# A change to a kernel

A Trainium2 kernel in raw Bass. Each change is traced through the code before it is run; then its result is given, and at the end why.

## The inputs

The reference program's inputs, by name, type and shape:

~~~text
x: float32 [6250, 128]
src: int32 [100000]
dst: int32 [100000]
edge_type_4: int32 [100000]
edge_type_64: int32 [100000]
edge_weight1: float32 [100000, 1]
L0_gnn_W1: float32 [4, 256, 128]
L0_gnn_b1: float32 [4, 128]
L0_gnn_W2: float32 [4, 128, 128]
L0_gnn_b2: float32 [4, 128]
L0_gnn_attn_w: float32 [4, 256]
L0_gnn_attn_b: float32 [4]
L0_gnn_w_ih: float32 [384, 128]
L0_gnn_w_hh: float32 [384, 128]
L0_gnn_b_ih: float32 [384]
L0_gnn_b_hh: float32 [384]
L0_gnn_ln_gamma: float32 [128]
L0_gnn_ln_beta: float32 [128]
L1_gnn_high_atts: float32 [1, 128]
L1_gnn_diff_atts: float32 [1, 128]
L2_gnn_weight: float32 [8, 128, 128]
L2_gnn_w_comp: float32 [64, 8]
L2_gnn_h_bias: float32 [128]
L2_gnn_loop_weight: float32 [128, 128]
L3_gnn_W1: float32 [128, 128]
L3_gnn_b1: float32 [128]
L3_gnn_W2: float32 [128, 128]
L3_gnn_b2: float32 [128]
L3_gnn_W3: float32 [128, 128]
L3_gnn_b3: float32 [128]
~~~

## The kernel

This version passes the check below. Parts that the changes do not touch are left out, as marked.

~~~python
import numpy as np
import concourse.bass as bass
from concourse import mybir
from contextlib import ExitStack
F32 = mybir.dt.float32
BF16 = mybir.dt.bfloat16
I32 = mybir.dt.int32
ALU = mybir.AluOpType
ACT = mybir.ActivationFunctionType
AX = mybir.AxisListType.X
ds = bass.ds
P = 128
N, E, H = 6250, 100000, 128
TYPES, RELS, BASES = 4, 64, 8
EPS = 1e-5
ALPHA = 0.5
LOWEST = -1e30
NW = -(-N // P) + 1
NP = NW * P
LASTW, LASTN = N // P, N % P
EC = -(-E // P)
LAST_EC = E - (P - 1) * EC
SPARE = EC - LAST_EC
G, R, R1 = 4, 4, 8
R3 = 8
R0 = 8
STEP = 32
TILES = -(-(-(-E // P) + NW) // STEP) * STEP
GROUPS = TILES // G
TP = TILES + STEP
SLOTS = P * TILES
BUCKETS = TYPES * NW
REAL = TYPES * (NW - 1)
CHUNK = REAL // 2
VG = -(-(TILES + (TYPES - 1) * (NW - 1)) // G)
VT = VG * G
COLS = 4
KG = -(-EC // COLS)
BATCH = 4
PF, SF = 6, 2
F_SRC, F_SRCT, F_KEYB, F_KEY, F_REL, F_WEIGHT = range(6)
SW = H + 2
HW = H + 4
LAG0 = 3
REG_DVE, REG_PE, REG_SP = 32, 64, 96
def bcast_mid(ap, n):
    return ap.unsqueeze(1).to_broadcast([ap.shape[0], n, ap.shape[1]])
def bcast_last(ap, n):
    return ap.unsqueeze(2).to_broadcast([ap.shape[0], ap.shape[1], n])
class Scope:
    def __init__(self, nc, name):
        self.nc, self.name, self.ctx, self.work, self.sems = nc, name, ExitStack(), ExitStack(), []
    def __enter__(self):
        self.ctx.__enter__()
        return self
    def __exit__(self, *a):
        self.work.close()
        if self.sems and a[0] is None:
            with self.nc.Block() as block:
                @block.sync
                def _(sp):
                    for semaphore in self.sems:
                        sp.sem_clear(semaphore)
        return self.ctx.__exit__(*a)
    def sb(self, name, shape, dt=F32):
        return self.ctx.enter_context(self.nc.sbuf_tensor(f"{self.name}_{name}", shape, dt))
    def ps(self, name, shape, dt=F32):
        return self.ctx.enter_context(self.nc.psum_tensor(f"{self.name}_{name}", shape, dt))
    def sem(self, name):
        self.sems.append(self.ctx.enter_context(self.nc.semaphore(f"{self.name}_{name}")))
        return self.sems[-1]
    def block(self):
        return self.work.enter_context(self.nc.Block())
def chained(engine, semaphore):
    count = [0]
    def link(instruction):
        count[0] += 1
        instruction.then_inc(semaphore, 1)
        engine.wait_ge(semaphore, count[0])
    return link
def wait(engine, semaphore, value):
    if not isinstance(value, int) or value > 0:
        engine.wait_ge(semaphore, value)
def for_windows(engine, body):
    for z in range(2):
        body(z, z, True)
    with engine.Fori(1, NW // 2) as i:
        for z in range(2):
            body(2 * i + z, z, False)
def for_groups(engine, stages, ring=R, groups=GROUPS):
    lags = [lag for lag, _ in stages]
    iters = groups // ring
    def step(k, i, r):
        for lag, stage in stages:
            g = k - lag
            if not isinstance(g, int) or 0 <= g < groups:
                stage(g, (r - lag) % ring, i + (r - lag) // ring)
    for k in range(min(0, *lags, 0), ring):
        step(k, k // ring, k % ring)
    with engine.Fori(1, iters - 1) as i:
        for r in range(ring):
            step(ring * i + r, i, r)
# ... lines 103 to 116 stand in the diff
    def bring(w, z, first):
        wait(pool, q["turned"], w - 1)
        pool.sem_inc(q["turns"], 1)
        for whole, staged in parts:
            last = pool.tensor_copy(staged[:, z, :], flat(whole[:, ds(w, 1), :]))
        last.then_inc(q["brought"], 1)
    for_windows(pool, bring)
def for_steps(engine, stages):
    for_groups(engine, stages, 2, NW)
def norm_vector(v, link, q, X, Y, tmp, st, n, relu=True):
    link(v.tensor_reduce(st[:, 0, :], X[:, :, :], AX, ALU.add))
    link(v.tensor_scalar(st[:, 0, :], st[:, 0, :], 1.0 / H, None, ALU.mult))
    v.tensor_tensor(Y[:, :, :], X[:, :, :], bcast_last(st[:, 0, :], H), ALU.subtract).then_inc(q["centred"], 1)
    v.wait_ge(q["squared"], 2 * n + 1)
    link(v.tensor_reduce(st[:, 1, :], tmp[:, :, :], AX, ALU.add))
    v.tensor_scalar(st[:, 1, :], st[:, 1, :], 1.0 / H, EPS, ALU.mult, ALU.add).then_inc(q["centred"], 1)
    v.wait_ge(q["squared"], 2 * n + 2)
    link(v.reciprocal(st[:, 1, :], st[:, 2, :]))
    link(v.tensor_tensor(Y[:, :, :], Y[:, :, :], bcast_last(st[:, 1, :], H), ALU.mult))
    if relu:
        link(v.tensor_scalar(Y[:, :, :], Y[:, :, :], 0.0, None, ALU.max))
def norm_scalar(act, q, Y, tmp, st, n):
    act.wait_ge(q["centred"], 2 * n + 1)
    act.activation(tmp[:, :, :], Y[:, :, :], ACT.Square).then_inc(q["squared"], 1)
    act.wait_ge(q["centred"], 2 * n + 2)
    act.activation(st[:, 2, :], st[:, 1, :], ACT.Sqrt).then_inc(q["squared"], 1)
def load_nodes(sp, X, x, loaded):
    sp.dma_start(X[:, 0:LASTW, :], x[0:LASTW * P, :].rearrange("(w p) h -> p w h", p=P)).then_inc(loaded, 16)
    sp.dma_start(X[0:LASTN, LASTW, :], x[LASTW * P:N, :]).then_inc(loaded, 16)
class Ranking:
    def __init__(self, s, K, name, n, ring, bucket, slot, psum, total, moves, place):
        self.K, self.n, self.ring, self.bucket, self.slot, self.psum = K, n, ring, bucket, slot, psum
        self.total, self.moves = total, moves
        self.per = 512 // n if n > 128 else COLS
        self.next, self.part = place(n).bitcast(I32), place(n).bitcast(I32)
        self.pieces = place(n).bitcast(BF16).rearrange("p (z n) -> p z n", z=2)
        self.hot, self.used, self.summed, self.moved, self.based, self.ranked, self.picked = (
            s.sem(f"{name}_{x}") for x in ("hot", "used", "summed", "moved", "based", "ranked", "picked"))
    def columns(self, k):
        return range(COLS * k, min(COLS * (k + 1), EC))
    def hot_of(self, i, j, count=1):
        return self.ring[:, i % 4, j * self.n:(j + count) * self.n]
    def hots(self, v, i):
        wait(v, self.used, i - 3)
        wait(v, self.picked, i - KG - 3)
        for j, c in enumerate(self.columns(i % KG)):
            o = v.tensor_scalar(self.hot_of(i, j), self.K["iota_b"][:, 0:self.n], self.bucket[:, c:c + 1], None, ALU.is_equal)
        o.then_inc(self.hot, 1)
    def count_hots(self, v):
        for k in range(KG):
            self.hots(v, k)
        v.wait_ge(self.used, KG)
    def count(self, pe):
        for k in range(KG):
            pe.wait_ge(self.hot, k + 1)
            n = len(self.columns(k))
            for j in range(n):
                m = pe.matmul(self.total, self.K["ones_b"][:, :], self.hot_of(k, j), start=(k == 0 and j == 0), stop=(k == KG - 1 and j == n - 1))
            m.then_inc(self.used, 1)
    def rank(self, pe):
        def group_sum(k):
            pe.wait_ge(self.hot, KG + k + 1)
            wait(pe, self.moved, k - 1)
# ... lines 180 to 213 left out
    def pick(self, v, link, rows):
# ... lines 215 to 217 left out
        for k in range(KG):
# ... lines 219 to 228 left out
            if k % BATCH == BATCH - 1 or k == KG - 1:
                v.wait_ge(self.picked, k + 1)
                rows(COLS * (k // BATCH) * BATCH, min(COLS * (k + 1), EC))
def prologue(nc, A, D, K, region):
    with Scope(nc, "pro") as s:
# ... lines 234 to 239 left out
        src, dst, typ, rel = (view(EC).bitcast(I32) for _ in range(4))
        weight, bucket_d, slot_d = view(EC), view(EC), view(EC)
# ... lines 242 to 245 left out
        wini, keyi, keyi_s = (view(EC).bitcast(I32) for _ in range(3))
# ... lines 247 to 262 left out
        wa, wb = (after_norm(TYPES * SW).rearrange("p (t c) -> p t c", c=SW) for _ in range(2))
        bias = after_norm(TYPES * SW)[0:1, :].rearrange("p (t c) -> p t c", c=SW)
        after_norm(2 * TP - 3 * TYPES * SW)
        hot_s = after_norm(4 * COLS * NW // 2).bitcast(BF16).rearrange("p (z c) -> p z c", z=4)
        tcol_s, passed_s = (flat_x[0:NW, n * TP:(n + 1) * TP] for n in range(2))
        assert 2 * TP <= late[0]
        bucket_s, slot_s = after_norm(EC), after_norm(EC)
        oa = after_norm(2 * TYPES * SW).rearrange("p (z c) -> p z c", z=2)
        hs, hT = (after_norm(2 * P).rearrange("p (z c) -> p z c", z=2) for _ in range(2))
        payd = K["slots"][:, 0:EC, :]
        pays = K["pays"]
        row_d, row_s = s.sb("row_d", [P, EC], I32), K["row_s"]
        spare_d, spare = s.sb("spare_d", [P, SPARE]), s.sb("spare", [P, SPARE])
        rowi, tilei = s.sb("rowi", [P, COLS * BATCH], I32), s.sb("tilei", [P, COLS * BATCH], I32)
        rowf, tilef = s.sb("rowf", [P, COLS * BATCH]), s.sb("tilef", [P, COLS * BATCH])
        cols = s.sb("cols", [P, 8])
        nti, nt, end, off = s.sb("nti", [P, NW], I32), s.sb("nt", [P, NW]), s.sb("end", [P, NW]), s.sb("off", [P, NW])
        st = s.sb("st", [P, 3, NW])
        masks = s.sb("masks_f", [P, 4])
        K["masks"] = s.sb("masks", [P, 1], I32)
        K.update({n: s.sb(n, [P, P], BF16) for n in ("ones_b", "before_b", "rest_b")})
        bank = s.ps("bank", [P, 8, 512])
        names = ("memset", "iota", "made", "cleared", "loaded_d", "loaded_r", "patterned", "zeroed", "keys", "paid", "paid_s", "rows_d", "rows_s",
                 "dve", "pool", "cols", "passed", "table", "tabled", "ends", "x_cleared", "x_loaded", "centred", "squared", "normed",
                 "w_cleared", "w_loaded", "turned", "copied", "pa_done", "pb_done", "pa_out", "pb_out", "brought", "slots_in")
        q = {n: s.sem(n) for n in names}
        stored_a = [s.sem(f"stored_a{z}") for z in range(2)]
        D_ = Ranking(s, K, "d", BUCKETS, hot_d, bucket_d, slot_d, [[bank[:, 2 * z + h, :] for h in range(2)] for z in range(2)],
                     bank[:, 5, 0:BUCKETS], [bank[:, 4 + 2 * z, 0:BUCKETS] for z in range(2)], view)
        S_ = Ranking(s, K, "s", NW, hot_s, bucket_s, slot_s, [[bank[:, 4 + z, :]] for z in range(2)],
                     bank[:, 0, 0:NW], [bank[:, 1 + z, 0:NW] for z in range(2)], after_norm)
        X, hid = K["x"], K["h"]
        half = TYPES * SW // 2
        ptr, pa, pb = bank[:, 6:8, :], bank[:, 0:2, :], bank[:, 2:4, :]
        taba = D["tab_src"].rearrange("(w p t) c -> w p (t c)", p=P, t=TYPES)
        block = s.block()
        def edge_array(engine, t, a, semaphore):
            for p0, p1 in ((0, 112), (112, P - 1)):
                engine.dma_start(t[p0:p1, :], a[p0 * EC:p1 * EC].rearrange("(p c) -> p c", c=EC)).then_inc(semaphore, 16)
            engine.dma_start(t[P - 1:P, 0:LAST_EC], a[(P - 1) * EC:E].rearrange("(p c) -> p c", p=1)).then_inc(semaphore, 16)
        @block.sync
        def _(sp):
            sp.wait_ge(q["cleared"], 1)
            edge_array(sp, dst, A["dst"], q["loaded_d"])
            edge_array(sp, src, A["src"], q["loaded_r"])
            edge_array(sp, rel, A["edge_type_64"], q["loaded_r"])
            sp.wait_ge(q["patterned"], 1)
            sp.dma_start(D["slots_d"][0:SLOTS, :].rearrange("(p t) f -> p (t f)", t=TILES), zero).then_inc(q["zeroed"], 16)
            sp.wait_ge(q["patterned"], 2)
            sp.dma_start(D["slots_s"][0:SLOTS, :].rearrange("(p t) f -> p (t f)", t=TILES), zero_s).then_inc(q["zeroed"], 16)
            sp.wait_ge(q["x_cleared"], 1)
            load_nodes(sp, X, A["x"], q["x_loaded"])
            sp.wait_ge(q["w_cleared"], 1)
            for t in range(TYPES):
                sp.dma_start(wa[:, t, 0:H], A["L0_gnn_W1"][t, 0:H, :]).then_inc(q["w_loaded"], 16)
                sp.dma_start(wb[:, t, 0:H], A["L0_gnn_W1"][t, H:2 * H, :]).then_inc(q["w_loaded"], 16)
                sp.dma_start(wa[:, t, H:H + 1], A["L0_gnn_attn_w"][t, 0:H].rearrange("(p a) -> p a", a=1)).then_inc(q["w_loaded"], 16)
                sp.dma_start(wb[:, t, H:H + 1], A["L0_gnn_attn_w"][t, H:2 * H].rearrange("(p a) -> p a", a=1)).then_inc(q["w_loaded"], 16)
            sp.dma_start(bias[0:1, :, 0:H], A["L0_gnn_b1"].rearrange("(a t) h -> a t h", a=1)).then_inc(q["w_loaded"], 16)
            sp.dma_start(bias[0:1, :, H], A["L0_gnn_attn_b"].rearrange("(a t) -> a t", a=1), allow_slow_non_contiguous=True).then_inc(q["w_loaded"], 16)
            for w in range(NW):
                sp.wait_ge(q["pa_out"], w + 1)
                sp.dma_start(taba[w, :, :], oa[:, w % 2, :]).then_inc(stored_a[w % 2], 16)
# ... lines 326 to 332 stand in the diff
        def _(pool):
            link = chained(pool, q["pool"])
            pool.iota(K["iota"][:, :], [[1, K["iota"].shape[1]]], base=0, channel_multiplier=0,
                      allow_small_or_imprecise_dtypes=True).then_inc(q["iota"], 1)
            pool.iota(K["pid"][:, :], [[0, 1]], base=0, channel_multiplier=1,
                      allow_small_or_imprecise_dtypes=True).then_inc(q["iota"], 1)
            z = zero.rearrange("p (t f) -> p t f", f=PF)
            link(pool.memset(zero, 0.0))
            pool.memset(z[:, :, F_KEYB:F_KEY + 1], -1.0).then_inc(q["patterned"], 1)
            link(pool.memset(zero_s, 0.0))
            pool.memset(zero_s.rearrange("p (t f) -> p t f", f=SF)[:, :, 1:2], -1.0).then_inc(q["patterned"], 1)
            pool.iota(spare[:, :], [[P, SPARE]], base=SLOTS + P - 1, channel_multiplier=0,
                      allow_small_or_imprecise_dtypes=True).then_inc(q["iota"], 1)
            pool.iota(c3, [[TYPES - 1, NW], [1, TYPES]], base=1, channel_multiplier=0,
                      allow_small_or_imprecise_dtypes=True).then_inc(q["iota"], 1)
            pool.iota(tcol, [[1, VT]], base=0, channel_multiplier=0, allow_small_or_imprecise_dtypes=True).then_inc(q["iota"], 1)
            pool.iota(tlast, [[G, GROUPS]], base=G - 1, channel_multiplier=0,
                      allow_small_or_imprecise_dtypes=True).then_inc(q["iota"], 1)
            pool.wait_ge(q["zeroed"], 32)
            pool.wait_ge(q["paid"], 3)
# ... lines 353 to 360 stand in the diff
            edge_array(act, typ, A["edge_type_4"], q["loaded_d"])
            edge_array(act, weight, A["edge_weight1"].rearrange("e a -> (e a)"), q["loaded_r"])
            act.wait_ge(q["loaded_r"], 16 * 9)
            act.activation(payd[:, :, F_SRC].bitcast(I32), src, ACT.Copy)
            act.activation(payd[:, :, F_REL], rel, ACT.Copy)
            act.activation(payd[:, :, F_WEIGHT], weight, ACT.Copy)
            act.wait_ge(q["keys"], 1)
            act.activation(payd[:, :, F_KEY], keyi, ACT.Copy).then_inc(q["paid"], 1)
            act.activation(pays[:, :, 0].bitcast(I32), dst, ACT.Copy)
            act.wait_ge(q["keys"], 2)
            act.activation(pays[:, :, 1], keyi_s, ACT.Copy).then_inc(q["paid_s"], 1)
            act.wait_ge(q["zeroed"], 32)
            norm_scalar(act, q, hid, tmp, st, 0)
            act.wait_ge(q["normed"], 1)
            def bring(w, z, turn):
                wait(act, q["turned"], w - 1)
                act.activation(hs[:, z, :], flat(hid[:, ds(w, 1), :]), ACT.Copy).then_inc(q["brought"], 1)
            def evacuate(w, z, turn):
                act.wait_ge(q["turned"], w + 1)
                wait(act, q["pb_done"], w - 1)
                act.activation(hT[:, z, :], ptr[:, z, 0:P], ACT.Copy).then_inc(q["copied"], 1)
                act.wait_ge(q["pa_done"], w + 1)
                if not isinstance(w, int) or w > 1:
                    act.wait_ge(stored_a[z], (w - z) * 8)
                act.activation(oa[:, z, :].rearrange("p (a c) -> p a c", a=2), pa[:, :, 0:half], ACT.Copy).then_inc(q["pa_out"], 1)
            for_steps(act, [(0, bring), (1, evacuate)])
        @block.vector
        def _(v):
            link = chained(v, q["dve"])
            for t, value in ((src, NP), (dst, NP), (typ, 0), (rel, 0)):
                v.memset(t[:, LAST_EC:EC], value)
            link(v.memset(weight[:, LAST_EC:EC], 0.0))
            v.nop().then_inc(q["cleared"], 1)
            v.memset(X[:, LASTW:NW, :], 0.0).then_inc(q["x_cleared"], 1)
            v.memset(K["ones"][:, :], 1.0)
            v.memset(K["ones_b"][:, :], 1.0)
            v.wait_ge(q["iota"], 2)
            link(v.tensor_scalar(K["ident"][:, :], K["iota"][:, 0:P], K["pid"][:, 0:1], None, ALU.is_equal))
            v.tensor_scalar(masks[:, 0:1], K["pid"][:, 0:1], 0.0, 63.0, ALU.is_equal, ALU.mult)
            v.tensor_scalar(masks[:, 1:2], K["pid"][:, 0:1], 1.0, 63.0 * 64, ALU.is_equal, ALU.mult)
            link(v.tensor_scalar(masks[:, 2:3], K["pid"][:, 0:1], 2.0, 63.0 * 64 * 64, ALU.is_equal, ALU.mult))
            link(v.tensor_reduce(masks[:, 3:4], masks[:, 0:3], AX, ALU.add))
            v.tensor_copy(K["masks"][:, :], masks[:, 3:4])
            v.tensor_copy(K["ident_b"][:, :], K["ident"][:, :])
            v.tensor_scalar(K["before_b"][:, :], K["iota"][:, 0:P], K["pid"][:, 0:1], None, ALU.is_gt)
            v.tensor_scalar(K["rest_b"][:, :], K["iota"][:, 0:P], K["pid"][:, 0:1], None, ALU.is_le)
            link(v.tensor_copy(K["iota_b"][:, :], K["iota"][:, 0:BUCKETS]))
            v.wait_ge(q["loaded_d"], 16 * 6)
            v.tensor_scalar(wini, dst, 7, None, ALU.logical_shift_right)
            link(v.tensor_scalar(keyi, dst, P - 1, None, ALU.bitwise_and))
            v.nop().then_inc(q["keys"], 1)
            link(v.scalar_tensor_tensor(bucket_d, wini, float(TYPES), typ, ALU.mult, ALU.add))
            D_.count_hots(v)
            v.wait_ge(q["iota"], 6)
            link(v.tensor_copy(total, D_.total))
            by_type = total.rearrange("p (w t) -> p w t", t=TYPES)
            link(v.tensor_reduce(ntd, by_type, AX, ALU.add))
            link(v.tensor_scalar(nti[:, :], ntd, float(P - 1), None, ALU.add))
            link(v.tensor_scalar(nti[:, :], nti[:, :], 7, None, ALU.logical_shift_right))
            link(v.tensor_scalar(ntd, nti[:, :], 1.0, None, ALU.max))
            link(v.tensor_tensor_scan(endd, ntd, K["ones"][:, 0:NW], 0.0, ALU.add, ALU.mult))
            link(v.tensor_tensor(offd, endd, ntd, ALU.subtract))
            starts = first.rearrange("p (w t) -> p w t", t=TYPES)
# ... lines 424 to 428 left out
            v.scalar_tensor_tensor(payd[:, :, F_SRCT].bitcast(I32), src, float(TYPES), typ, ALU.mult, ALU.add).then_inc(q["paid"], 1)
            v.scalar_tensor_tensor(payd[:, :, F_KEYB], bucket_d, float(P), keyi, ALU.mult, ALU.add).then_inc(q["paid"], 1)
            link(v.tensor_scalar(spare_d[:, :], wini[:, LAST_EC:EC], float(NW), None, ALU.is_equal))
            link(v.tensor_tensor(spare_d[:, :], spare_d[:, :], spare[:, :], ALU.mult))
            def rows_of(slot, row, done):
                def rows(c0, c1):
# ... lines 435 to 444 left out
                    v.scalar_tensor_tensor(row[:, c0:c1], rowf[:, 0:n], float(TILES), tilef[:, 0:n], ALU.mult, ALU.add).then_inc(done, 1)
# ... lines 446 to 484 left out
            v.tensor_scalar(pairs_of(REG_PE, 2 * G + 1)[:, :, 0:G], fours(inti, REG_PE), R0 * G - 1, None, ALU.bitwise_and)
# ... lines 486 to 566 left out
            for_windows(pe, products)
            pe.wait_ge(q["pa_out"], NW)
            pe.wait_ge(q["pb_out"], NW)
            S_.count(pe)
            S_.rank(pe)
            pe.wait_ge(q["ends"], 2)
            pe.matmul(bank[0:NW, 7, 0:1], end[0:1, :], K["ones"][0:1, 0:1], start=True, stop=True).then_inc(q["cols"], 1)
            pe.wait_ge(q["passed"], 2)
            for h in range(2):
                m = pe.matmul(bank[0:1, 6 + h, 0:TP // 2], K["ones"][0:NW, 0:1], passed_s[:, h * (TP // 2):(h + 1) * (TP // 2)], start=True, stop=True)
            m.then_inc(q["table"], 1)
def load_windows_of(nc, K, side, g, before=0):
    if isinstance(g, int):
        first = max(G * g - before, 0)
        at = slice(first, G * (g + 1))
    else:
        at = ds(g * G - before, G + before)
    _, windows = nc.values_load_multi_w_load_instructions(
        K["tile_win"][0:1, side, at], engines=[mybir.EngineType.DVE], min_val=0, max_val=NW - 1,
        skip_runtime_bounds_check_because="the chip clamps the windows to NW - 1 as it works them out")
    return [windows[0]] * (G + before - len(windows)) + list(windows)
def edges0(nc, A, D, K, region):
    with Scope(nc, "edge0") as s:
        place = K["x"][:, :, :].rearrange("p w h -> p (w h)")
        used = [0]
        def view(n):
            used[0] += n
            return place[:, used[0] - n:used[0]]
        rows = view(R0 * G * SW).rearrange("p (r c) -> p r c", c=SW)
        hotT = view(2 * G * P).rearrange("p (z n) -> p z n", z=2)
        hidden = view(2 * G * SW).rearrange("p (z g c) -> p z g c", z=2, g=G)
        assert used[0] <= NW * H
        hot = s.sb("hot", [P, 4, G, P])
        p_t = s.ps("p_t", [P, 2, 512])
        p_h = s.ps("p_h", [P, 2, 2, 512])
        p_a = s.ps("p_a", [P, 2, 512])
        q = {n: s.sem(n) for n in ("counted", "hot", "turned", "copied", "summed", "scored", "hidden", "product", "added",
                                   "tiles_in", "freed")}
        gathered = [K["pool_sems"].pop() for _ in range(R0)]
        block = s.block()
        slots, regs = K["slots"], K["regs"]
        sums, table = region[:, 0:BUCKETS, :], region[:, 1:BUCKETS + 1, :]
        two = G // 2
        def load_registers(engine, row, g, n, most, first=0, count=None):
            count = count or n
            at = slice(g * n + first, g * n + first + count) if isinstance(g, int) else ds(g * n + first, count)
            _, values = nc.values_load_multi_w_load_instructions(
                regs[row:row + 1, at], engines=[engine], min_val=0, max_val=most,
                skip_runtime_bounds_check_because="the chip bounds the tiles and buckets as it works them out")
            return list(values)
        @block.sync
        def _(sp):
            def tile_in(g, slot, turn):
                sp.wait_ge(gathered[slot], 16 * G * (turn + 1))
                sp.sem_inc(q["tiles_in"], 1)
            def tile_out(g, slot, turn):
                at = slice(g, g + 1) if isinstance(g, int) else ds(g, 1)
                pairs = sp.value_load(regs[REG_SP:REG_SP + 1, at], min_val=1, max_val=VG)
                sp.wait_ge(q["summed"], pairs)
                sp.sem_inc(q["freed"], 1)
            for_groups(sp, [(0, tile_in), (LAG0, tile_out)], R0)
        @block.gpsimd
        def _(pool):
# ... lines 630 to 635 stand in the diff
        def _(v):
            v.memset(hidden[:, :, :, H + 1:H + 2], 1.0).then_inc(q["counted"], 1)
            def hots(g, slot, turn):
                tiles = load_registers(mybir.EngineType.DVE, REG_DVE, g, 2 * G, TILES - 1, 0, G)
                wait(v, q["product"], g - 3)
                for j in range(G):
                    o = v.tensor_scalar(hot[:, slot, j, :], K["iota"][:, 0:P], slots[:, ds(tiles[j], 1), F_KEYB],
                                        K["negoff"][:, ds(G * g + j, 1)], ALU.subtract, ALU.is_equal)
                o.then_inc(q["hot"], 1)
            def accumulate(g, slot, turn):
                buckets = load_registers(mybir.EngineType.DVE, REG_DVE, g, 2 * G, BUCKETS - 1, G, G)
                v.wait_ge(q["product"], g + 1)
                for j in range(G):
                    at = flat(sums[:, ds(buckets[j], 1), :])
                    wait(v, q["added"], G * g + j)
                    v.scalar_tensor_tensor(at, at, K["keep"][:, ds(G * g + j, 1)], p_a[:, j // two, (j % two) * SW:(j % two + 1) * SW],
                                           ALU.mult, ALU.add).then_inc(q["added"], 1)
            for_groups(v, [(-1, hots), (3, accumulate)], 4, VG)
        @block.tensor
        def _(pe):
            def turn_hots(g, slot, turn):
                pe.wait_ge(q["hot"], g + 1)
                wait(pe, q["copied"], g - 1)
                for j in range(G):
                    m = pe.transpose(p_t[:, slot % 2, j * P:(j + 1) * P], hot[:, slot, j, :], K["ident"][:, :])
                m.then_inc(q["turned"], 1)
            def inputs(g, slot, turn):
                n = 2 * G + 1
                places = load_registers(mybir.EngineType.PE, REG_PE, g, n, R0 * G - 1, 0, G)
                buckets = load_registers(mybir.EngineType.PE, REG_PE, g, n, BUCKETS - 1, G, G)
                last = slice(g * n + 2 * G, (g + 1) * n) if isinstance(g, int) else ds(g * n + 2 * G, 1)
                groups = pe.value_load(regs[REG_PE:REG_PE + 1, last], min_val=1, max_val=GROUPS)
                pe.wait_ge(q["copied"], g + 1)
                wait(pe, q["hidden"], g - 1)
                pe.wait_ge(q["tiles_in"], groups)
                for j in range(G):
                    at = p_h[:, slot % 2, j // two, (j % two) * SW:(j % two) * SW + H + 1]
                    pe.matmul(at, K["ident"][:, :], flat(rows[:, ds(places[j], 1), 0:H + 1]), start=True, stop=False)
                    m = pe.matmul(at, hotT[:, slot % 2, j * P:(j + 1) * P], flat(table[:, ds(buckets[j], 1), 0:H + 1]), start=False, stop=True)
                m.then_inc(q["summed"], 1)
            def outputs(g, slot, turn):
                pe.wait_ge(q["hidden"], g + 1)
                wait(pe, q["added"], G * g)
                for j in range(G):
                    m = pe.matmul(p_a[:, j // two, (j % two) * SW:(j % two + 1) * SW], hot[:, slot, j, :], hidden[:, slot % 2, j, :], start=True, stop=True)
                m.then_inc(q["product"], 1)
            pe.wait_ge(q["counted"], 1)
            for_groups(pe, [(0, turn_hots), (2, outputs), (1, inputs)], 4, VG)
        @block.scalar
        def _(act):
            def copy_hots(g, slot, turn):
                act.wait_ge(q["turned"], g + 1)
                wait(act, q["summed"], g - 1)
                act.activation(hotT[:, slot % 2, :], p_t[:, slot % 2, :], ACT.Copy).then_inc(q["copied"], 1)
            def hide(g, slot, turn):
                z = slot % 2
                act.wait_ge(q["summed"], g + 1)
                wait(act, q["product"], g - 1)
                act.activation(hidden[:, z, :, H].rearrange("p (a b) -> p a b", a=2), p_h[:, z, :, :][:, :, H:H + SW + 1:SW],
                               ACT.Sigmoid).then_inc(q["scored"], 1)
                act.wait_ge(q["scored"], g + 1)
                for j in range(G):
                    a = act.activation(hidden[:, z, j, 0:H], p_h[:, z, j // two, (j % two) * SW:(j % two) * SW + H], ACT.Relu,
# ... lines 699 to 702 left out
def middle(nc, A, D, K, region):
# ... lines 704 to 706 left out
    with Scope(nc, "mid") as s:
        comp = s.sb("comp", [RELS, BASES])
        rel = s.sb("rel", [P, 2, G, 1], BF16)
        relhot = s.sb("relhot", [RELS, 2, G, P])
        coef = s.sb("coef", [P, 2, G, BASES])
        place = X[:, :, :].rearrange("p w h -> p (w h)")
        used = [0]
        def view(n, z=1, parts=P):
            used[0] += n
            assert used[0] <= NW * H
            at = place[0:parts, used[0] - n:used[0]]
            return at.rearrange("p (z c) -> p z c", z=z) if z > 1 else at
        w2 = view(TYPES * H, TYPES)
        b2 = view(H, parts=TYPES)
        wi, wh = view(3 * H), view(3 * H)
        bi, bh = view(3 * H, parts=1), view(3 * H, parts=1)
        sT = view(2 * TYPES * P, 2)
        hs, hT = view(2 * H, 2), view(2 * P, 2)
        accs = view(2 * TYPES * SW, 2)
        cT = view(2 * P, 2, TYPES)
        aT = view(2 * P, 2)
        rz = view(4 * H, 2)
        new = view(4 * H).rearrange("p (z a h) -> p z a h", z=2, a=2)
        st = s.sb("st", [P, 3, NW])
        gb = s.sb("gb", [P, 2, H])
        hd = s.sb("hd", [P, 2, H])
        tmp = flat_region[:, 0:NW * H].rearrange("p (w h) -> p w h", w=NW)
        rows = flat_region[:, NW * H:NW * (H + HW)].rearrange("p (w c) -> p w c", w=NW)
        p_s = s.ps("p_s", [P, 2, 512])
        p_h = s.ps("p_h", [P, 2, 512])
        p_a = s.ps("p_a", [P, 2, 512])
        p_g = s.ps("p_g", [P, 2, 512])
        p_r, p_c = p_s[0:RELS, :, :], p_g[:, :, 0:G * BASES]
        q = {n: s.sem(n) for n in ("comp_in", "rel_staged", "rel_row", "relhot_done", "coef_sum", "coef_done",
                                   "counted", "loaded", "turned", "s_copied", "h_copied", "agg", "agg_copied",
                                   "gates", "rz_done", "arg", "tanh_done", "step", "gru_done", "h_brought", "a_brought",
                                   "cleared", "x_loaded", "dve", "centred", "squared", "ready", "rows_tanh", "rows_done", "stored", "degree", "root")}
        coef_out = [s.sem(f"coef_out{z}") for z in range(2)]
        block = s.block()
        slots = K["slots"]
        LOADS = 1 + 1 + 4
        @block.sync
        def _(sp):
            sp.dma_start(comp[:, :], A["L2_gnn_w_comp"]).then_inc(q["comp_in"], 16)
            sp.dma_start(w2, A["L0_gnn_W2"].rearrange("t k h -> k t h")).then_inc(q["loaded"], 16)
            sp.dma_start(b2, A["L0_gnn_b2"]).then_inc(q["loaded"], 16)
            for t, n in ((wi, "w_ih_t"), (wh, "w_hh_t")):
                sp.dma_start(t[:, :], A[n]).then_inc(q["loaded"], 16)
            for t, n in ((bi, "L0_gnn_b_ih"), (bh, "L0_gnn_b_hh")):
                sp.dma_start(t[:, :], A[n].rearrange("(a n) -> a n", a=1)).then_inc(q["loaded"], 16)
            for j, n in enumerate(("L0_gnn_ln_gamma", "L0_gnn_ln_beta")):
                sp.dma_start(gb[:, j, :], A[n].rearrange("(a h) -> a h", a=1).to_broadcast([P, H])).then_inc(q["x_loaded"], 16)
            for j, n in enumerate(("L1_gnn_high_atts", "L1_gnn_diff_atts")):
                sp.dma_start(hd[:, j, :], A[n].to_broadcast([P, H])).then_inc(q["x_loaded"], 16)
            def store(g, slot, turn):
                sp.wait_ge(q["coef_done"], g + 1)
                sp.dma_start(D["coef"][:, ds(g * (G * BASES), G * BASES)],
                             coef[:, slot % 2, :, :].rearrange("p g b -> p (g b)")).then_inc(coef_out[slot % 2], 16)
            for_groups(sp, [(0, store)])
            for z in range(2):
                sp.wait_ge(coef_out[z], 8 * GROUPS)
            sp.wait_ge(q["cleared"], 1)
            load_nodes(sp, X, A["x"], q["x_loaded"])
            sp.wait_ge(q["rows_done"], 1)
# ... lines 771 to 782 stand in the diff
            def relation_rows(g, slot, turn):
                pe.wait_ge(q["rel_staged"], g + 1)
                wait(pe, q["relhot_done"], g - 1)
                for j in range(G):
                    m = pe.matmul(p_r[:, slot % 2, j * P:(j + 1) * P], rel[:, slot % 2, j, :].to_broadcast([P, RELS]), K["ident_b"][:, :],
                                  start=True, stop=True)
                m.then_inc(q["rel_row"], 1)
            def relation_coefs(g, slot, turn):
                pe.wait_ge(q["relhot_done"], g + 1)
                wait(pe, q["coef_done"], g - 1)
                for j in range(G):
                    m = pe.matmul(p_c[:, slot % 2, j * BASES:(j + 1) * BASES], relhot[:, slot % 2, j, :], comp[:, :], start=True, stop=True)
                m.then_inc(q["coef_sum"], 1)
            for_groups(pe, [(0, relation_rows), (1, relation_coefs)])
            pe.wait_ge(q["loaded"], 16 * LOADS)
            def turn(w, z, _):
                wait(pe, q["s_copied"], w - 1)
                wait(pe, q["h_copied"], 2 * (w - 1))
                pe.wait_ge(q["h_brought"], w + 1)
                pe.wait_ge(q["a_brought"], w + 1)
                a = accs[:, z, :].rearrange("p (t c) -> p t c", c=SW)
                for t in range(TYPES):
                    pe.transpose(p_s[:, z, t * P:(t + 1) * P], a[:, t, 0:H], K["ident"][:, :])
                pe.transpose(p_h[:, z, 0:P], hs[:, z, :], K["ident"][:, :])
                pe.transpose(p_h[0:TYPES, z, P:2 * P], a[:, :, H], K["ident"][:, :]).then_inc(q["turned"], 1)
            def products(w, z, _):
                pe.wait_ge(q["s_copied"], w + 1)
                pe.wait_ge(q["h_copied"], 2 * (w + 1))
                wait(pe, q["agg_copied"], w - 1)
                for t in range(TYPES):
                    pe.matmul(p_a[:, z, 0:P], w2[:, t, :], sT[:, z, t * P:(t + 1) * P], start=(t == 0), stop=False)
                pe.matmul(p_a[:, z, 0:P], b2[:, :], cT[:, z, :], start=False, stop=True).then_inc(q["agg"], 1)
                pe.wait_ge(q["agg_copied"], w + 1)
                wait(pe, q["gru_done"], w - 1)
                g, one = p_g[:, z, :], K["ones"][0:1, :]
                pe.matmul(g[:, 0:2 * H], aT[:, z, :], wi[:, 0:2 * H], start=True, stop=False)
                pe.matmul(g[:, 0:2 * H], hT[:, z, :], wh[:, 0:2 * H], start=False, stop=False)
                pe.matmul(g[:, 0:2 * H], one, bi[:, 0:2 * H], start=False, stop=False)
                pe.matmul(g[:, 0:2 * H], one, bh[:, 0:2 * H], start=False, stop=True)
                pe.matmul(g[:, 2 * H:3 * H], aT[:, z, :], wi[:, 2 * H:3 * H], start=True, stop=False)
                pe.matmul(g[:, 2 * H:3 * H], one, bi[:, 2 * H:3 * H], start=False, stop=True)
                pe.matmul(g[:, 3 * H:4 * H], hT[:, z, :], wh[:, 2 * H:3 * H], start=True, stop=False)
                pe.matmul(g[:, 3 * H:4 * H], one, bh[:, 2 * H:3 * H], start=False, stop=True).then_inc(q["gates"], 1)
            for_steps(pe, [(0, turn), (1, products)])
        @block.scalar
        def _(act):
            def relations(g, slot, turn):
                wait(act, q["rel_row"], g - 1)
                act.activation(rel[:, slot % 2, :, :], slots[:, ds(g * G, G), F_REL:F_REL + 1], ACT.Copy).then_inc(q["rel_staged"], 1)
            for_groups(act, [(0, relations)])
            def bring(w, z, _):
                wait(act, q["turned"], w - 1)
                act.activation(hs[:, z, :], flat(hid[:, ds(w, 1), :]), ACT.Copy).then_inc(q["h_brought"], 1)
            def gates(w, z, _):
                act.wait_ge(q["turned"], w + 1)
                wait(act, q["agg"], w - 1)
                act.activation(sT[:, z, :], p_s[:, z, :], ACT.Copy).then_inc(q["s_copied"], 1)
                act.wait_ge(q["agg"], w + 1)
                wait(act, q["gates"], w - 1)
                act.activation(aT[:, z, :], p_a[:, z, 0:P], ACT.Copy).then_inc(q["agg_copied"], 1)
                act.wait_ge(q["gates"], w + 1)
                wait(act, q["gru_done"], w - 1)
                act.activation(rz[:, z, :], p_g[:, z, 0:2 * H], ACT.Sigmoid).then_inc(q["rz_done"], 1)
# ... lines 846 to 911 left out
def edges1(nc, D, K, acc):
    with Scope(nc, "edge1") as s:
# ... lines 914 to 933 left out
        gathered = [K["pool_sems"].pop() for _ in range(R1)]
# ... lines 935 to 939 left out
        def _(pool):
            pool.wait_ge(q["loaded"], 16)
            gather_groups(pool, R1, q["sums"], gathered, [(rows, D["tab1"], slots, 0)])
        @block.scalar
        def _(act):
            act.wait_ge(q["loaded"], 16)
            act.wait_ge(q["cleared"], 1)
            def scores(g, slot, turn):
                act.wait_ge(q["other_done"], g + 1)
                act.wait_ge(gathered[slot], 16 * G * (turn + 1))
# ... lines 950 to 1148 left out
def edges2(nc, D, K, acc):
# ... lines 1150 to 1153 left out
    with Scope(nc, "edge2") as s:
# ... lines 1155 to 1159 left out
        gathered = [K["pool_sems"].pop() for _ in range(R)]
# ... lines 1161 to 1166 left out
        def _(pool):
            gather_groups(pool, R, q["product"], gathered, [(rows, D["tab2"], slots, F_SRC)])
        @block.scalar
        def _(act):
            act.wait_ge(q["loaded"], 16)
            def scale(g, slot, turn):
                act.wait_ge(gathered[slot], 16 * G * (turn + 1))
# ... lines 1174 to 1180 left out
        def _(v):
# ... lines 1182 to 1186 left out
            def chain(g, slot, turn):
                sums = not isinstance(g, int) or g >= 2
                w = load_windows_of(nc, K, 0, g - 2) if sums else None
                v.wait_ge(gathered[slot], 16 * G * (turn + 1))
# ... lines 1191 to 1194 left out
                done = 0
                for b in range(2, VB):
                    for j in range(G):
                        if sums and (j == 0 or (b, j) == (VB - 1, G // 2)):
                            accumulate(g - 2, (slot - 2) % R, done, w)
                            done += 1
# ... lines 1201 to 1206 left out
                if sums:
                    for j in range(done, G):
# ... lines 1209 to 1249 left out
def table3(nc, A, D, K, layer, own):
    hid = K["h"]
    with Scope(nc, f"tab3_{layer}") as s:
# ... lines 1253 to 1260 left out
        def _(sp):
            sp.dma_start(wt[:, :], A[f"L3_gnn_W{layer}"]).then_inc(q["loaded"], 16)
            parts = 5
            n = NW // parts
            for j in range(parts):
                sp.wait_ge(q["out"], n * (j + 1))
                sp.dma_start(tab[:, n * j:n * (j + 1), :], own[:, n * j:n * (j + 1), :]).then_inc(q["stored"], 16)
            sp.wait_ge(q["stored"], 16 * parts)
# ... lines 1269 to 1296 left out
def edges3(nc, D, K, layer, acc):
    with Scope(nc, f"edge3_{layer}") as s:
# ... lines 1299 to 1302 left out
        gathered = [K["pool_sems"].pop() for _ in range(R3)]
# ... lines 1304 to 1306 left out
        def _(pool):
            gather_groups(pool, R3, q["product"], gathered, [(rows, D[f"tab3_{layer}"], slots, F_SRC)])
# ... lines 1309 to 1325 left out
        def _(pe):
            def products(g, slot, turn):
                pe.wait_ge(q["onehot_done"], g + 1)
                pe.wait_ge(gathered[slot], 16 * G * (turn + 1))
# ... lines 1330 to 1362 left out
def build(nc, A, out, stop=99):
# ... lines 1364 to 1372 left out
    with Scope(nc, "all") as s:
        K = {
# ... lines 1375 to 1379 left out
            "pool_sems": [s.ctx.enter_context(nc.semaphore(f"pool_dma{n}")) for n in range(R0 + R + 3 * R3 + R1)],
            "scattered": [s.ctx.enter_context(nc.semaphore(f"scattered{z}")) for z in range(4)],
# ... lines 1382 to 1385 left out
        with Scope(nc, "acc0") as a:
            K["pays"], K["row_s"] = a.sb("pays", [P, EC, SF]), a.sb("row_s", [P, EC], I32)
# ... lines 1388 to 1425 left out
~~~

## The check

Each version is built for the chip and then run in the instruction-level simulator with its race detector on. The run must end, and the outputs must be finite and agree with the reference within bounds. A version can fail by a data race, a semaphore race, a deadlock, NaN or inf, wrong values, a read of memory that it has not written, or a refusal by the build. The simulator fills memory that was never written with NaN and refuses most reads of bytes that still belong to an earlier tile. The race detector takes semaphore waits and drains, with what follows from them, as order. Queue order serves between TensorE's matmuls and transposes, except in the row-tile case below; on another engine it does not order a compute instruction's write after an earlier compute instruction's read, whatever the distance. It also counts as data races, when nothing orders them, two engines on one PSUM bank and 32-partition quadrant, reads included; two matmuls from different row tiles of one tiling mode into one bank and quadrant; and two Pool instructions in which different Q7 cores both read or both write the same 16 partitions, the cores being counted from each operand's start partition. A wait on an engine's compute instruction covers its earlier compute instructions. Most reads of SBUF or PSUM bytes last written under another tensor's name are refused, padding included.

## Change 1, to the kernel above

~~~diff
--- before.py
+++ after.py
@@ -103,14 +103,24 @@
     for k in range(ring * (iters - 1), groups + max(lags)):
         step(k, k // ring, k % ring)
 def gather_groups(pool, ring, freed, gathered, parts):
+    each = 16 * G * len(parts)
     for g in range(GROUPS):
         slot = g % ring
         wait(pool, freed, g - ring + 1)
         for j in range(G):
+            if j == G // 2 and g:
+                pool.wait_ge(gathered[(g - 1) % ring], each * ((g - 1) // ring + 1))
             for rows, table, slots, field in parts:
                 index = slots[:, G * g + j, field:field + 1].bitcast(I32)
                 pool.indirect_dma_start(out=rows[:, slot, j, :], out_offset=None, in_=table[:, :],
                                         in_offset=bass.IndirectOffsetOnAxis(ap=index, axis=0)).then_inc(gathered[slot], 16)
+def scatter_columns(pool, semaphores, c):
+    g, j = divmod(c, G)
+    if j == G // 2 and g:
+        pool.wait_ge(semaphores[(g - 1) % 2], 16 * G * ((g - 1) // 2 + 1))
+    return semaphores[g % 2]
+def columns_of(z):
+    return sum(1 for c in range(EC) if c // G % 2 == z)
 def flat(ap):
     return ap.rearrange("p a f -> p (a f)")
 def bring_windows(pool, q, parts):
@@ -326,7 +336,7 @@
             for z in range(2):
                 sp.wait_ge(stored_a[z], 16 * (NW // 2))
             for z in range(2):
-                sp.wait_ge(K["scattered"][z], 16 * (EC // 2))
+                sp.wait_ge(K["scattered"][z], 16 * columns_of(z))
             sp.dma_start(K["slots"][:, :, :], D["slots_d"][0:SLOTS, :].rearrange("(p t) f -> p t f", t=TILES)).then_inc(q["slots_in"], 16)
             sp.wait_ge(q["slots_in"], 16)
         @block.gpsimd
@@ -353,8 +363,9 @@
             for c in range(EC):
                 if c % (COLS * BATCH) == 0:
                     pool.wait_ge(q["rows_d"], c // (COLS * BATCH) + 1)
+                done = scatter_columns(pool, K["scattered"][0:2], c)
                 pool.indirect_dma_start(out=D["slots_d"][:, :], out_offset=bass.IndirectOffsetOnAxis(ap=row_d[:, c:c + 1], axis=0),
-                                        in_=payd[:, c, :], in_offset=None).then_inc(K["scattered"][c % 2], 16)
+                                        in_=payd[:, c, :], in_offset=None).then_inc(done, 16)
         @block.scalar
         def _(act):
             act.wait_ge(q["cleared"], 1)
@@ -630,6 +641,8 @@
             for g in range(GROUPS):
                 wait(pool, q["freed"], g - R0 + 1)
                 for j in range(G):
+                    if j == G // 2 and g:
+                        pool.wait_ge(gathered[(g - 1) % R0], 16 * G * ((g - 1) // R0 + 1))
                     pool.indirect_dma_start(out=rows[:, (g % R0) * G + j, :], out_offset=None, in_=D["tab_src"][:, :],
                                             in_offset=bass.IndirectOffsetOnAxis(ap=slots[:, G * g + j, F_SRCT:F_SRCT + 1].bitcast(I32), axis=0)).then_inc(gathered[g % R0], 16)
         @block.vector
@@ -771,12 +784,13 @@
             sp.dma_start(D["tab1"].rearrange("(w p) c -> p w c", p=P), rows).then_inc(q["stored"], 16)
             sp.wait_ge(q["stored"], 16)
             for z in range(2):
-                sp.wait_ge(K["scattered"][2 + z], 16 * (EC // 2))
+                sp.wait_ge(K["scattered"][2 + z], 16 * columns_of(z))
         @block.gpsimd
         def _(pool):
             for c in range(EC):
+                done = scatter_columns(pool, K["scattered"][2:4], c)
                 pool.indirect_dma_start(out=D["slots_s"][:, :], out_offset=bass.IndirectOffsetOnAxis(ap=K["row_s"][:, c:c + 1], axis=0),
-                                        in_=K["pays"][:, c, :], in_offset=None).then_inc(K["scattered"][2 + c % 2], 16)
+                                        in_=K["pays"][:, c, :], in_offset=None).then_inc(done, 16)
         @block.tensor
         def _(pe):
             pe.wait_ge(q["comp_in"], 16)
~~~

### Trace

1. The hunks, in order:
- `gather_groups`: adds `each` and a Pool wait on `gathered[(g - 1) % ring]` halfway through each group after the first. It serves edges1, edges2 and edges3, so it touches their `rows` and the `gathered` semaphores.
- New helpers `scatter_columns` (a Pool wait, and the choice of semaphore) and `columns_of` (a count of columns per semaphore).
- Prologue sync: the waits on `K["scattered"][0]` and `[1]` take new totals.
- Prologue gpsimd: scatters into `slots_d` increment `done` where they incremented `K["scattered"][c % 2]`.
- edges0 gpsimd: the same mid-group wait, on `gathered[(g - 1) % R0]`.
- middle sync and gpsimd: the same as the prologue, for `K["scattered"][2:4]` and `slots_s`.

2. Constants. NW = 49 + 1 = 50. EC = ceil(100000/128) = 782. TILES = ceil((782 + 50)/32)·32 = 832, and GROUPS = 832/4 = 208. The rings are 4 (edges2) and 8 (edges0, edges1, edges3), and 208 divides by both. 782 = 4·195 + 2, so the scatter has groups 0 to 194 of four columns, and group 195 holds only c = 780 and 781.

3. `gather_groups`, ring 8, one part. `each` = 16·4·1 = 64.
- g = 0: `if j == G // 2 and g` is false, and four gathers take `gathered[0]` to 64.
- g = 1: two gathers go out on `gathered[1]`, then the wait is `gathered[0]` >= 64·(0//8 + 1) = 64. Exactly four gathers of 16 have been issued on it.
- g = 8: `wait(pool, freed, 1)`, two gathers on slot 0, then `gathered[7]` >= 64·(7//8 + 1) = 64, from group 7 alone.
- g = 9: `gathered[0]` >= 64·(8//8 + 1) = 128, from groups 0 and 8.
- g = 207: slot 7; the wait is `gathered[6]` >= 64·(206//8 + 1) = 64·26 = 1664. Groups 6, 14, ..., 206 are 26 in number and give 1664.

Every target equals all that has been issued on that semaphore.

4. Ring 4: g = 4 waits on `gathered[3]` >= 64·(3//4 + 1) = 64, and g = 207 on `gathered[2]` >= 64·(206//4 + 1) = 64·52 = 3328. Groups 2, 6, ..., 206 are 52, which gives 3328. The printed calls each pass a list of one tuple, so `len(parts)` is 1, matching the consumers' `16 * G * (turn + 1)`.

5. Could a later gather fill a count for an earlier one that is unfinished? The Trainium skill's DMA page warns of this: two DMAs in flight on one semaphore make an intermediate count meaningless, because each engine posts its own part. At the wait in group g, the next group using slot (g - 1) % ring is g - 1 + ring, which stands later in Pool's program. So no increment beyond the target exists at that moment, and the target needs all 16 parts of all four gathers. The wait names one unique set of increments.

6. Could the new wait close a cycle with the consumers? Pool waits for gathers it has already issued; these have passed their own `freed` wait and need nothing further from another engine to complete. For example, in edges2 at g = 4, Pool passes `freed` >= 1 first and then waits on group 3, whose four gathers went out earlier. The consumers wait for `gathered[slot]` of a complete group. While Pool pauses at group g, everything through g - 1 has been issued, and its landing releases both Pool and the consumer of g - 1. No consumer result is needed for that landing, so there is no cycle.

7. Destination reuse: `wait(pool, freed, g - ring + 1)` still precedes every write of group g, and the new wait sits after it. The slot and the `rows` index are unchanged. The consumers' waits keep their totals, because every gather still increments `gathered[slot]` by 16. No write moves ahead of a read it used to follow.

8. edges0 has its own loop. At g = 1, j = 2 the wait is `gathered[0]` >= 64; at g = 9 it is `gathered[0]` >= 128; at g = 207 it is `gathered[6]` >= 1664. The increments go to `gathered[g % R0]`, four times 16. The reader is `sp.wait_ge(gathered[slot], 16 * G * (turn + 1))`, then `tiles_in`. The `freed` increment for a group comes from `tile_out`, three steps after `tile_in`, and needs `summed`. Could Pool's pause starve that? With lag 3, `tile_out(0)` comes after `tile_in(3)`, so Pool must supply groups 0 to 3 before `freed` reaches 1. Pool first needs `freed` >= 1 at g = 8. The pauses within groups 1 to 7 rest only on landed gathers, so groups 0 to 7 all go out.

9. Scatter, prologue. `divmod(c, 4)`:
- c = 0 to 3: semaphore 0, no wait.
- c = 4, 5: semaphore 1. c = 6 (g = 1, j = 2): semaphore 0 >= 64·(0//2 + 1) = 64, four scatters issued.
- c = 10 (g = 2): semaphore 1 >= 64·(1//2 + 1) = 64, from group 1. Columns 8 and 9 went to semaphore 0, whose earlier wait has already been passed.
- c = 14 (g = 3): semaphore 0 >= 64·(2//2 + 1) = 128, from groups 0 and 2.
- c = 778 (g = 194): semaphore 1 >= 64·(193//2 + 1) = 64·97 = 6208, from the 97 odd groups 1 to 193.
- c = 780, 781 (g = 195): j is 0 and 1, so there is no wait, and they increment semaphore 1.

Each target is again the full issued count.

10. Final totals. Is the partial group counted? Even groups 0, 2, ..., 194 are 98, so semaphore 0 gets 392 columns; odd groups 1 to 193 give 97·4 = 388, plus two from group 195, so 390. `columns_of` uses `c // G % 2`, which groups as `(c // G) % 2`, and returns 392 and 390; the sum is 782 = EC. The sync waits become 6272 and 6240 against increments of the same totals. The old constant 16·391 = 6256 on each matched the `c % 2` split of 782 columns; left in place it would have hung on semaphore 1, but the hunk replaces both printed waits. No DMA remains uncounted when sync loads `K["slots"]` from `slots_d`.

11. Do scatters in the prologue depend on anything behind the new waits? `pool.wait_ge(q["rows_d"], c // 16 + 1)` stands before `scatter_columns`. At c = 16, g = 4 and j = 0, so the two waits do not even meet on one column. The vector's `rows_d` increments need no scatter completion in the printed lines, and the scatter loop is the last thing in the block's Pool body. Parts of the ranking and of `rows_of` are left out, but the scattered semaphores in the printed code are read only by sync and now Pool. The loop closes without a cycle.

12. middle: `K["scattered"][2:4]` is a slice of a list of four, so `semaphores[0]` is entry 2 and `[1]` is entry 3. The sync waits on `2 + z` take `columns_of(z)`, which is the same order. Sync gets there after `stored`, and nothing printed on Pool needs sync, so both queues finish. The semaphores differ from the prologue's pair and start at zero.

13. Python and engine legality: `each`, `g` and `c` are plain integers; `done` in the gpsimd bodies is local and does not touch the `done` argument of `rows_of`. The helpers are defined at module level before use. `pool.wait_ge` on a DMA semaphore takes multiples of 16. No tensor, slot or operand is added, and no PSUM is involved.

14. Weighing: at most about six scatters or gathers are now outstanding per loop, and no ordering is removed. The riskiest piece is the uneven scatter total, closed by `sum(1 for c in range(EC) if c // G % 2 == z)`, which gives 392 and 390. The mid-group waits are exact at the first, middle and last trips. The forecast is a pass; what remains open is only an omitted line with another use of these semaphores.

Verdict before the run: it passes the check (chance of passing: 95 in 100).

### Result

The version passed the check. It also gave the right result on a Trainium2 chip.

## Why change 1 passed

A near version failed with a semaphore race:

~~~text
SemaphoreRace: Pool (I-222) waits for semaphore $144 scattered0 >= 16, which can be met by Pool (I-213) (incremented it to 16) and also by Pool (I-219) (incremented it to 32): on hardware the wait may pass after either.
~~~

From that version to this one (the hunks that bear on the fault; one other is left out):

~~~diff
--- before.py
+++ after.py
@@ -24,5 +24,4 @@
 G, R, R1 = 4, 4, 8
 R3 = 8
-FLIGHT = 3
 R0 = 8
 STEP = 32
@@ -105,19 +104,22 @@
         step(k, k // ring, k % ring)
 def gather_groups(pool, ring, freed, gathered, parts):
+    each = 16 * G * len(parts)
     for g in range(GROUPS):
         slot = g % ring
         wait(pool, freed, g - ring + 1)
         for j in range(G):
+            if j == G // 2 and g:
+                pool.wait_ge(gathered[(g - 1) % ring], each * ((g - 1) // ring + 1))
             for rows, table, slots, field in parts:
-                landed(pool, gathered, G * g + j - FLIGHT, ring)
                 index = slots[:, G * g + j, field:field + 1].bitcast(I32)
                 pool.indirect_dma_start(out=rows[:, slot, j, :], out_offset=None, in_=table[:, :],
                                         in_offset=bass.IndirectOffsetOnAxis(ap=index, axis=0)).then_inc(gathered[slot], 16)
-def landed(pool, gathered, tile, ring):
-    if tile >= 0:
-        pool.wait_ge(gathered[tile // G % ring], 16 * (G * (tile // G // ring) + tile % G + 1))
-def scattered(pool, semaphores, column):
-    if column >= 0:
-        pool.wait_ge(semaphores[column % 2], 16 * (column // 2 + 1))
+def scatter_columns(pool, semaphores, c):
+    g, j = divmod(c, G)
+    if j == G // 2 and g:
+        pool.wait_ge(semaphores[(g - 1) % 2], 16 * G * ((g - 1) // 2 + 1))
+    return semaphores[g % 2]
+def columns_of(z):
+    return sum(1 for c in range(EC) if c // G % 2 == z)
 def flat(ap):
     return ap.rearrange("p a f -> p (a f)")
@@ -335,5 +337,5 @@
                 sp.wait_ge(stored_a[z], 16 * (NW // 2))
             for z in range(2):
-                sp.wait_ge(K["scattered"][z], 16 * (EC // 2))
+                sp.wait_ge(K["scattered"][z], 16 * columns_of(z))
             sp.dma_start(K["slots"][:, :, :], D["slots_d"][0:SLOTS, :].rearrange("(p t) f -> p t f", t=TILES)).then_inc(q["slots_in"], 16)
             sp.wait_ge(q["slots_in"], 16)
@@ -362,7 +364,7 @@
                 if c % (COLS * BATCH) == 0:
                     pool.wait_ge(q["rows_d"], c // (COLS * BATCH) + 1)
-                scattered(pool, K["scattered"][0:2], c - FLIGHT)
+                done = scatter_columns(pool, K["scattered"][0:2], c)
                 pool.indirect_dma_start(out=D["slots_d"][:, :], out_offset=bass.IndirectOffsetOnAxis(ap=row_d[:, c:c + 1], axis=0),
-                                        in_=payd[:, c, :], in_offset=None).then_inc(K["scattered"][c % 2], 16)
+                                        in_=payd[:, c, :], in_offset=None).then_inc(done, 16)
         @block.scalar
         def _(act):
@@ -640,5 +642,6 @@
                 wait(pool, q["freed"], g - R0 + 1)
                 for j in range(G):
-                    landed(pool, gathered, G * g + j - FLIGHT, R0)
+                    if j == G // 2 and g:
+                        pool.wait_ge(gathered[(g - 1) % R0], 16 * G * ((g - 1) // R0 + 1))
                     pool.indirect_dma_start(out=rows[:, (g % R0) * G + j, :], out_offset=None, in_=D["tab_src"][:, :],
                                             in_offset=bass.IndirectOffsetOnAxis(ap=slots[:, G * g + j, F_SRCT:F_SRCT + 1].bitcast(I32), axis=0)).then_inc(gathered[g % R0], 16)
~~~

The change could most easily break on a wait whose target is less than what has already been issued on its semaphore. In `scatter_columns` the wait stands at `j == G // 2`, and `return semaphores[g % 2]` gives a whole group of four columns one semaphore. At c = 6 columns 0 to 3 are all that `semaphores[0]` has had, so the target 64 can be met in one way only. `gather_groups` and edges0 do likewise: the slot waited on next takes increments a ring later.

The near version shows what that prevents. With `FLIGHT = 3` and `K["scattered"][c % 2]`, c = 3 waits for `scattered0` >= 16 after c = 0 and c = 2 have both been issued on it. The message says exactly this: I-213 brings it to 16, I-219 to 32, and I-222 "can be met by" either. That those are columns 0, 2 and 3 is likely; the message names no columns.

The rule is in the message and in the Trainium skill's DMA page: two DMAs in flight on one semaphore can fill an intermediate count between them, so, where nothing orders the one after the other, only a total over everything issued proves landing. The uneven split is then counted by `columns_of`: 392 and 390 columns, 6272 and 6240, where 16·391 = 6256 would never be met on the second semaphore.

The trace in hindsight. Step 5 decided it, with the counts in steps 3, 4, 8 and 9: each wait's target equals everything issued so far on its semaphore, and the next group on that slot comes later in Pool's program. Step 10's recount holds: 98 even groups give 392 columns, 97 odd groups plus two columns give 390, together 782. Step 11 noted that parts of the ranking and `rows_of` are left out, and step 12's zero start for the second pair rests on its allocation, whose surrounding lines are partly omitted. The passing run settles for the simulator the doubt about another use of these semaphores, and the chip run separately gave the right result.

To carry over. When a throttle is added to a stream of DMAs that share semaphores, check at each wait that its target equals everything issued on that semaphore so far, or that each increment beyond the target is ordered after those it counts, and recount the final totals if the split among semaphores changes.
